# A change to a kernel

A Trainium2 kernel in raw Bass. Each change is traced through the code before it is run; then its result is given, and at the end why.

## The inputs

From the reference program:

~~~python
kernel_name = 'mk_decoder_preln_d1_seqx_r8_0d26a7'
~~~

The reference program's inputs, by name, type and shape:

~~~text
x: float32 [4, 256, 256]
ctx_1024: float32 [4, 256, 128]
L0_attn_q_w: float32 [256, 256]
L0_attn_q_b: float32 [256]
L0_attn_k_w: float32 [256, 256]
L0_attn_k_b: float32 [256]
L0_attn_v_w: float32 [256, 256]
L0_attn_v_b: float32 [256]
L0_attn_o_w: float32 [256, 256]
L0_attn_o_b: float32 [256]
L0_xattn_Wq: float32 [128, 128]
L0_xattn_bq: float32 [128]
L0_xattn_Wk: float32 [128, 128]
L0_xattn_bk: float32 [128]
L0_ffn_W1: float32 [1024, 256]
L0_ffn_W2: float32 [256, 1024]
L0_ffn_W3: float32 [1024, 256]
~~~

## The kernel

This version passes the check below. Parts that the changes do not touch are left out, as marked.

~~~python
# ... lines 1 to 8 stand in the diff
    TOK, D = x.shape
    T = TOK // P
    B = 4
    S = TOK // B
    G, TG = 2, T // 2
    N = TG * P
    K = D // P
    HD = 16
    HC = P // HD
    H = w1T.shape[1]
    J = H // P
    LN_EPS, Z_EPS = 1e-5, 1e-6
    RSQRT_SEED = 0x5F3759DF
# ... lines 22 to 24 left out
    ctx = ExitStack()
    with ctx:
        def sb(name, shape, dt=f32):
            return ctx.enter_context(nc.sbuf_tensor(name, shape, dt))
        def sem(name):
            return ctx.enter_context(nc.semaphore(name))
        res = sb("res", [P, T, D])
        ln = sb("ln", [P, T, D])
# ... lines 33 to 37 left out
        kvs = sb("kvs", [P, T, 2 * K, KVW])
        ctx_sb = sb("ctx_sb", [P, TOK])
        ek = ctx_sb[:, :].rearrange("p (t c) -> p t c", c=D)
        wqkv = [sb("wqkv_hi", [P, K, 3 * D], f32r), sb("wqkv_lo", [P, K, 3 * D], f32r)]
        wqkv_raw = kvs[:, :, :, :].rearrange("p t c w -> p (t c w)")[:, 0:K * 3 * D].rearrange(
            "p (k n) -> p k n", k=K)
        wo = sb("wo", [P, K, D])
        wxq = sb("wxq", [P, 2, P])
        xqk = sb("xqk", [P, B, 2, S])
        att = xqk
        attT = sb("attT", [P, B, K, S])
        w13_raw = sb("w13_raw", [P, 2, H])
        w13 = [sb("w13_hi", [P, 2, K, H], f32r), sb("w13_lo", [P, 2, K, H], f32r)]
        w2a = sb("w2a", [P, J, D])
        w2b = sb("w2b", [P, J, D])
        w2s = [sb("w2s_hi", [P, 2, D], f32r), sb("w2s_lo", [P, 2, D], f32r)]
        w2 = [sb("w2_hi", [P, J, D], f32r), sb("w2_lo", [P, J, D], f32r)]
        kvx = sb("kvx", [P, B, K, P + HC])
# ... lines 56 to 77 stand in the diff
        zs = sb("zs", [P, K, HC])
        rz = sb("rz", [P, K, HC])
        bank = [ctx.enter_context(nc.psum_tensor(f"bank{i}", [P, 512], f32)) for i in range(8)]
        ring_at = {"wide": 0, "up": 0, "late": 0}
        RINGS = {"wide": (0, 1, 2, 3, 4, 5, 6, 7), "up": (0, 1, 2), "late": (3, 4, 5)}
        ACC = (6, 7)
        where = {}
        before = {}
        last_in = [None] * 8
        def place(unit, ring):
            b = RINGS[ring][ring_at[ring] % len(RINGS[ring])] if isinstance(ring, str) else ring
# ... lines 89 to 101 stand in the diff
        xqk_done = sem("xqk_done")
        max_done = sem("max_done")
        exp_done = sem("exp_done")
        att_done = sem("att_done")
        attT_done = sem("attT_done")
# ... lines 107 to 114 left out
        attn_done = sem("attn_done")
        aT_done = sem("aT_done")
        xob_done = sem("xob_done")
        x1_done = sem("x1_done")
        x2_done = sem("x2_done")
        ready = sem("ready")
        wqkv_hi = sem("wqkv_hi_done")
        wqkv_lo = sem("wqkv_lo_done")
# ... lines 123 to 129 left out
        silu_done = sem("silu_done")
        hid_done = sem("hid_done")
        hid_hi = sem("hid_hi_done")
        hid_lo = sem("hid_lo_done")
        out_done = sem("out_done")
        stored = sem("stored")
        def emptied(unit):
            kind, n = unit
# ... lines 138 to 151 stand in the diff
            for j in range(J):
                place(("gate", g * J + j), "up")
# ... lines 154 to 160 stand in the diff
        def _(sp):
            def load(name, dst, src):
                sp.dma_start(dst, src).then_inc(loaded[name], 16)
# ... lines 164 to 172 stand in the diff
                for k in range(K):
                    n = 2 * i + k
                    if n >= 2:
                        sp.wait_ge(w13_lo, n - 1)
                        sp.wait_ge(w13_hi, n - 1)
                    load(f"{m}{k}", w13_raw[:, n % 2, :], w[k * P:(k + 1) * P, :])
            ot = tiles(out)
            for n in range(2 * G):
                sp.wait_ge(out_done, n + 1)
                sp.dma_start(ot[:, 2 * n:2 * n + 2, :], res[:, 2 * n:2 * n + 2, :]).then_inc(stored, 16)
# ... lines 183 to 195 stand in the diff
                nc.gpsimd.tensor_tensor(half, half, ob[:, :].unsqueeze(1).to_broadcast([P, TG, D]),
                                        ALU.add).then_inc(xob_done, 1)
            residual_bias(0)
            pool.wait_ge(loaded["w2"], 16)
            src, dst = w2a, w2b
            for s, step in enumerate((1, 2, 4)):
# ... lines 202 to 205 left out
                nc.gpsimd.tensor_tensor(o[:, :, 0, :], a[:, :, 0, :], a[:, :, 1, :], ALU.add).then_inc(fly, 1)
                nc.gpsimd.tensor_tensor(o[:, :, 1, :], a[:, :, 0, :], a[:, :, 1, :], ALU.subtract).then_inc(fly, 1)
                src, dst = dst, src
                if s == 0:
                    residual_bias(1)
            for n in range(4):
                pool.wait_ge(w2s_hi, n + 1)
                if n:
# ... lines 214 to 221 stand in the diff
                                                w13[0][:, m // 2, m % 2, :], ALU.subtract).then_inc(w13_lo, 1)
            for i in range(G * J):
                pool.wait_ge(hid_done, i + 1)
                pool.wait_ge(hid_hi, i + 1)
                if i >= 3:
                    pool.wait_ge(mm["down"], i - 2)
                nc.gpsimd.tensor_tensor(hs[1][:, i % 3, :], hid[:, i % 2, :], hs[0][:, i % 3, :],
                                        ALU.subtract).then_inc(hid_lo, 1)
        @block.scalar
# ... lines 231 to 258 stand in the diff
                                     ACT.Identity, bias=xqb[:, which:which + 1]).then_inc(xqk_done, 1)
            def softmax_exp(b):
                act.wait_ge(max_done, b + 1)
                for i in range(2):
                    last = nc.scalar.activation(att[:, b, i, :], bank[where["energy", b]][:, i * S:(i + 1) * S],
                                                ACT.Exp, bias=nmx[:, b, i:i + 1], accum_out=sums[:, b, i:i + 1])
                last.then_inc(exp_done, 1)
            def turn_hi(layer, n):
                act.wait_ge(mm[f"lnT{layer}"], n + 1)
                copy(lnT[0][:, n // 2, n % 2, :], bank[where[f"lnT{layer}", n]][:, :], turned_hi[layer])
# ... lines 269 to 274 stand in the diff
            def turn_att(b):
                act.wait_ge(mm["attT"], b + 1)
                copy(attT[:, b, :, :].rearrange("p k s -> p (k s)"), bank[where["attT", b]][:, :], attT_done)
# ... lines 278 to 284 stand in the diff
                g, m = n // 2, n % 2
                src = bank[where["q", n]][:, :]
                nc.scalar.activation(eq[:, m, :], src, ACT.Relu, scale=-1.0, bias=qbn[:, m:m + 1]).then_inc(q_clamped, 1)
                nc.scalar.activation(qp[:, g, m, :], src, ACT.Identity, bias=qb1[:, m:m + 1])
                act.wait_ge(q_clamped, n + 1)
                nc.scalar.activation(eq[:, m, :], eq[:, m, :], ACT.Exp, scale=-1.0).then_inc(q_exp, 1)
            def k_part(t):
                act.wait_ge(kv_done, t + 1)
                if t >= TG:
                    act.wait_ge(k_done, t - TG + 1)
                e = ek[:, t % TG, :]
                nc.scalar.activation(e.rearrange("p (k c) -> p k c", k=K), kvs[:, t, 0:K, 0:P],
                                     ACT.Relu, scale=-1.0, bias=one[:, 0:1]).then_inc(k_clamped, 1)
                act.wait_ge(k_clamped, t + 1)
                nc.scalar.activation(e, e, ACT.Exp, scale=-1.0).then_inc(k_exp, 1)
            def split_w13(m):
                act.wait_ge(loaded[("w10", "w11", "w30", "w31")[m]], 16)
                copy(w13[0][:, m // 2, m % 2, :], w13_raw[:, m % 2, :], w13_hi)
            def split_w2(n):
                act.wait_ge(fly, 6)
                if n:
                    act.wait_ge(mm["w2h"], n)
                    act.wait_ge(w2s_lo, n)
                copy(w2s[0][:, :, :], w2b[:, 2 * n:2 * n + 2, :], w2s_hi)
            def turned_w2(n):
                act.wait_ge(mm["w2h"], n + 1)
                nc.scalar.activation(w2[0][:, 2 * n:2 * n + 2, :].rearrange("p j d -> p (j d)"),
                                     bank[where["w2h", n]][:, :], ACT.Copy, scale=HAD_SCALE).then_inc(w2_hi, 1)
            def silu(i):
                act.wait_ge(mm["gate"], i + 1)
                if i >= 2:
                    act.wait_ge(hid_done, i - 1)
                nc.scalar.activation(gated[:, i % 2, :], bank[where["gate", i]][:, :], ACT.Silu).then_inc(silu_done, 1)
            def hidden_hi(i):
                act.wait_ge(hid_done, i + 1)
# ... lines 320 to 339 stand in the diff
            turn_att(1)
            q_parts(2)
# ... lines 342 to 376 stand in the diff
        def _(dve):
            links = [0]
            def link(ins):
                links[0] += 1
# ... lines 381 to 420 stand in the diff
                nc.vector.tensor_tensor(lnT[1][:, n // 2, n % 2, :], bank[where[f"lnT{layer}", n]][:, :],
                                        lnT[0][:, n // 2, n % 2, :].bitcast(f32),
                                        ALU.subtract).then_inc(turned_lo[layer], 1)
            def row_max(b):
                dve.wait_ge(mm["energy"], b + 1)
                nc.vector.reduce_max(nmx[:, b, :], bank[where["energy", b]][:, :].rearrange("p (i s) -> p i s", i=2),
                                     AX.X, negate=True).then_inc(max_done, 1)
            def softmax_norm(b):
                dve.wait_ge(exp_done, b + 1)
                link(nc.vector.reciprocal(rsum[:, b, :], sums[:, b, :]))
                settle()
                for i in range(2):
                    last = nc.vector.tensor_scalar(att[:, b, i, :], att[:, b, i, :], rsum[:, b, i:i + 1], None, ALU.mult)
                last.then_inc(att_done, 1)
# ... lines 435 to 438 left out
            def kv_bias(t):
                dve.wait_ge(mm["kv"], t + 1)
                nc.vector.tensor_tensor(kvs[:, t, :, 0:P], bank[where["kv", t]][:, :].rearrange("p (c w) -> p c w", w=P),
                                        kvb[:, :].rearrange("p (c w) -> p c w", w=P), ALU.add).then_inc(kv_done, 1)
            def k_elu(t):
                dve.wait_ge(k_exp, t + 1)
                k1 = kvs[:, t, 0:K, 0:P]
                nc.vector.tensor_tensor(k1, ek[:, t % TG, :].rearrange("p (k c) -> p k c", k=K), k1,
                                        ALU.max).then_inc(k_done, 1)
            def kv_blocks(b):
                dve.wait_ge(mm["kvm"], b + 1)
                src = bank[where["kvm", b]][:, 0:K * KVW].rearrange("p (k w) -> p k w", k=K)
                nc.vector.tensor_tensor(kvx[:, b, :, 0:P], src[:, :, 0:P],
                                        headmask.unsqueeze(1).to_broadcast([P, K, P]), ALU.mult)
                nc.vector.tensor_tensor(kvx[:, b, :, P:P + HC], src[:, :, P:P + 1].to_broadcast([P, K, HC]),
                                        headcols.unsqueeze(1).to_broadcast([P, K, HC]), ALU.mult).then_inc(kvx_done, 1)
            def attn_rows(t):
                dve.wait_ge(mm["attn"], t + 1)
                src = bank[where["attn", t]][:, 0:K * (P + HC)].rearrange("p (k w) -> p k w", k=K)
                link(nc.vector.tensor_scalar(zs[:, :, :], src[:, :, P:P + HC], Z_EPS, None, ALU.add))
                settle()
                link(nc.vector.reciprocal(rz[:, :, :], zs[:, :, :]))
                settle()
                nc.vector.tensor_tensor(ln[:, t, :].rearrange("p (k h e) -> p k h e", k=K, h=HC),
                                        src[:, :, 0:P].rearrange("p k (h e) -> p k h e", h=HC),
                                        rz[:, :, :].unsqueeze(3).to_broadcast([P, K, HC, HD]),
                                        ALU.mult).then_inc(attn_done, 1)
            def add_residual(kind, n, done):
                dve.wait_ge(mm[kind], n + 1)
                two = res[:, 2 * n:2 * n + 2, :].rearrange("p t c -> p (t c)")
                nc.vector.tensor_tensor(two, bank[where[kind, n]][:, :], two, ALU.add).then_inc(done, 1)
            def w2_low(n):
                dve.wait_ge(w2_hi, n + 1)
                dve.wait_ge(mm["w2h"], n + 1)
                nc.vector.scalar_tensor_tensor(out=w2[1][:, 2 * n:2 * n + 2, :].rearrange("p j d -> p (j d)"),
                                               in0=bank[where["w2h", n]][:, :], scalar=HAD_SCALE,
                                               in1=w2[0][:, 2 * n:2 * n + 2, :].rearrange("p j d -> p (j d)").bitcast(f32),
                                               op0=ALU.mult, op1=ALU.subtract).then_inc(w2_lo, 1)
            def hidden(i):
                dve.wait_ge(silu_done, i + 1)
                dve.wait_ge(mm["lin"], i + 1)
                if i >= 2:
                    dve.wait_ge(hid_hi, i - 1)
                    dve.wait_ge(hid_lo, i - 1)
                nc.vector.tensor_tensor(hid[:, i % 2, :], bank[where["lin", i]][:, :], gated[:, i % 2, :],
                                        ALU.mult).then_inc(hid_done, 1)
            def output(n):
# ... lines 486 to 530 stand in the diff
                    k_elu(t - 1)
            k_elu(T - 1)
# ... lines 533 to 564 stand in the diff
                    output(0)
                    output(1)
            output(2)
            output(3)
        @block.tensor
        def _(pe):
            def claim(*unit):
                if before[unit] is not None:
                    pe.wait_ge(*emptied(before[unit]))
                return bank[where[unit]]
            def cross_projection(n):
                h, which = n // 2, n % 2
# ... lines 577 to 585 stand in the diff
                ps = claim("energy", b)
                pe.wait_ge(xqk_done, 2 * (b // 2) + 2)
                for i in range(2):
# ... lines 589 to 603 stand in the diff
                ps = claim("attT", b)
                pe.wait_ge(att_done, b + 1)
                for k in range(K):
                    for i in range(2):
                        last = nc.tensor.transpose(ps[:, k * S + i * P:k * S + (i + 1) * P],
                                                   att[:, b, i, k * P:(k + 1) * P], ident)
                last.then_inc(mm["attT"], 1)
            def query(n):
# ... lines 612 to 615 left out
                pe.wait_ge(wqkv_lo, 1)
                for i, (wp, xp) in enumerate(PARTS):
                    for k in range(K):
                        last = nc.tensor.matmul(ps[:, :], wqkv[wp][:, k, m * P:(m + 1) * P], lnT[xp][:, g, k, :],
                                                start=(i == 0 and k == 0), stop=(i == 2 and k == K - 1))
                last.then_inc(mm["q"], 1)
# ... lines 622 to 628 stand in the diff
                                                start=(i == 0 and k == 0), stop=(i == 2 and k == K - 1))
                last.then_inc(mm["kv"], 1)
            def key_times_value(b):
                ps = claim("kvm", b)
# ... lines 633 to 637 left out
                last.then_inc(mm["kvm"], 1)
            def attention(t):
                g, r = t // TG, t % TG
                ps = claim("attn", t)
                pe.wait_ge(q_done, 2 * g + 2)
                pe.wait_ge(kvx_done, t // 2 + 1)
                W = P + HC
# ... lines 645 to 647 left out
                last.then_inc(mm["attn"], 1)
            def rows_times(stage, n, weights):
                ps = claim(stage, n)
                for i in range(2):
                    t = 2 * (n % 2) + i
                    for k in range(K):
                        last = nc.tensor.matmul(ps[:, i * D:(i + 1) * D], colT[:, n // 2, k, t * P:(t + 1) * P],
                                                weights(k), start=(k == 0), stop=(k == K - 1))
                last.then_inc(mm[stage], 1)
            def project(g):
                pe.wait_ge(aT_done, 2 * g + 2)
                pe.wait_ge(loaded["ow"], 16)
                for n in (2 * g, 2 * g + 1):
                    rows_times("o", n, lambda k: wo[:, k, :])
            def cross(g):
                pe.wait_ge(turned2, 2 * g + 2)
                pe.wait_ge(attT_done, 2 * g + 2)
                for n in (2 * g, 2 * g + 1):
# ... lines 666 to 672 stand in the diff
                    last = nc.tensor.matmul(ps[:, :], had_r[:, :], w2s[part][:, :, :].rearrange("p j d -> p (j d)"),
                                            start=(part == 1), stop=(part == 0))
                last.then_inc(mm["w2h"], 1)
            def up(i):
# ... lines 677 to 683 left out
                for which, stage in enumerate(("gate", "lin")):
                    ps = claim(stage, i)
                    for n, (wp, xp) in enumerate(PARTS):
# ... lines 687 to 690 left out
                    last.then_inc(mm[stage], 1)
            def down(i):
                g, j = i // J, i % J
                if j == 0:
                    for n in range(2):
                        claim("acc", 2 * g + n)
# ... lines 697 to 700 left out
                for t in range(TG):
                    ps = bank[ACC[t // 2]][:, (t % 2) * D:(t % 2 + 1) * D]
                    for n, (wp, xp) in enumerate(PARTS):
                        last = nc.tensor.matmul(ps, hs[xp][:, i % 3, t * P:(t + 1) * P], w2[wp][:, j, :],
# ... lines 705 to 722 stand in the diff
            key_times_value(1)
            query(2)
            query(3)
            for t in range(TG):
# ... lines 727 to 757 stand in the diff
            down(G * J - 1)
def kernel(**inputs):
    import numpy as np
    import concourse.bacc as bacc
    from concourse.bass_utils import run_bass_kernel_spmd
    P, HD, D = 128, 16, 256
    ones = np.ones((1, 1), np.float32)
    had = ones
# ... lines 766 to 786 stand in the diff
    aps = [nc.dram_tensor(n, v.shape, mybir.dt.float32, kind="ExternalInput").ap() for n, v in arrays.items()]
    out = nc.dram_tensor("out", (a["x"].size // D, D), mybir.dt.float32, kind="ExternalOutput").ap()
    decoder_layer(nc, *aps, out)
    r = run_bass_kernel_spmd(nc, [arrays], core_ids=[0])
    return r.results[0]["out"].reshape(a["x"].shape)
~~~

## The check

Each version is built for the chip and then run in the instruction-level simulator with its race detector on. The run must end, and the outputs must be finite and agree with the reference within bounds. A version can fail by a data race, a semaphore race, a deadlock, NaN or inf, wrong values, a read of memory that it has not written, or a refusal by the build. The simulator fills memory that was never written with NaN and refuses most reads of bytes that still belong to an earlier tile.

## Change 1, to the kernel above

~~~diff
--- before.py
+++ after.py
@@ -1,8 +1,7 @@
 import concourse.bass as bass
 from concourse import mybir
 from contextlib import ExitStack
-def decoder_layer(nc, x, ctxT, q_wT, k_wT, v_wT, o_wT, xq_wT, xk_wT, w1T, w3T, w2T,
-                  q_b, xq_b, xk_b, k_b, v_b, o_b, consts, out):
+def decoder_layer(nc, x, ctxT, q_wT, kv_wT, o_wT, xqk_wT, w1T, w3T, w2T, row_bias, cols, out):
     f32, f32r, i32 = mybir.dt.float32, mybir.dt.float32r, mybir.dt.int32
     ALU, ACT, AX = mybir.AluOpType, mybir.ActivationFunctionType, mybir.AxisListType
     P = 128
@@ -56,22 +55,22 @@
         gated = qp[:, 0, :, :]
         hid = qp[:, 1, :, :]
         hs = [sb("hid_hi", [P, 3, N], f32r), sb("hid_lo", [P, 3, N], f32r)]
-        kvb = sb("kvb", [P, 2 * D])
-        ob = sb("ob", [P, D])
-        qb = sb("qb", [P, K])
+        rowb = sb("rowb", [P, 3 * D])
+        kvb, ob = rowb[:, 0:2 * D], rowb[:, 2 * D:3 * D]
         qb1 = sb("qb1", [P, K])
-        xqb = sb("xqb", [P, 2])
-        cst = sb("cst", [P, 2 * P + P + HC])
+        cst = sb("cst", [P, 3 * P + HC + K + 2])
         ident, had, headmask = cst[:, 0:P], cst[:, P:2 * P], cst[:, 2 * P:3 * P]
         headcols = cst[:, 3 * P:3 * P + HC]
+        qb, xqb = cst[:, 3 * P + HC:3 * P + HC + K], cst[:, 3 * P + HC + K:3 * P + HC + K + 2]
         had_r = sb("had_r", [P, P], f32r)
         qbn = sb("qbn", [P, K])
         one = sb("one", [P, 1])
         stats = sb("stats", [P, TG, 6])
-        mv = sb("mv", [P, TG, 2])
+        mv = sb("mv", [P, 3, T, 2])
         ve = sb("ve", [P, TG])
         nt = sb("nt", [P, TG])
-        rstd = sb("rstd", [P, TG])
+        rstd = sb("rstd", [P, 3, T])
+        shift2 = sb("shift2", [P, T])
         nmx = sb("nmx", [P, B, 2])
         sums = sb("sums", [P, B, 2])
         rsum = sb("rsum", [P, B, 2])
@@ -89,13 +88,14 @@
             if isinstance(ring, str):
                 ring_at[ring] += 1
             where[unit], before[unit], last_in[b] = b, last_in[b], unit
-        DMA_NAMES = ("x0", "x1", "consts", "ctx", "wxq", "wxk", "qw", "kw", "vw", "w2", "ow", "w10", "w11",
-                     "w30", "w31", "qb", "xqb", "xkb", "kb", "vb", "ob")
+        DMA_NAMES = ("x0", "x1", "cols", "ctx", "wxqk", "qw", "kvw", "w2", "ow", "w10", "w11", "w30", "w31", "rowb")
         loaded = {n: sem("loaded_" + n) for n in DMA_NAMES}
         mm = {n: sem("mm_" + n) for n in ("xqk", "lnT0", "lnT1", "lnT2", "energy", "q", "kv", "kvm", "attn",
                                           "aT", "attT", "o", "xm", "w2h", "gate", "lin", "down")}
         chain = sem("dve_chain")
-        normed = [sem(f"normed{i}") for i in range(3)]
+        normed = {0: sem("ln1_rows"), 2: sem("ln3_rows")}
+        scale2 = sem("ln2_scale")
+        shifted2 = sem("ln2_shifted")
         turned_hi = {0: sem("ln1T_hi"), 2: sem("ln3T_hi")}
         turned_lo = {0: sem("ln1T_lo"), 2: sem("ln3T_lo")}
         turned2 = sem("ln2T")
@@ -138,14 +138,16 @@
             return {"xqk": xqk_done, "lnT0": turned_lo[0], "lnT1": turned2, "lnT2": turned_lo[2],
                     "energy": exp_done, "q": q_exp, "kv": kv_done, "kvm": kvx_done, "attn": attn_done,
                     "aT": aT_done, "attT": attT_done, "o": x1_done, "xm": x2_done, "w2h": w2_lo,
-                    "gate": silu_done, "lin": hid_done, "acc": out_done}[kind], n + 1
-        EARLY = ([("xqk", i) for i in range(4)] + [("lnT0", 0), ("lnT0", 1), ("energy", 0), ("energy", 1),
-                 ("q", 0), ("q", 1)] + [("kv", i) for i in range(4)] + [("energy", 2), ("energy", 3)]
-                 + [("lnT0", 2), ("lnT0", 3), ("attT", 0), ("attT", 1), ("kvm", 0), ("kvm", 1), ("q", 2), ("q", 3)]
+                    "gate": silu_done, "lin": hid_done, "acc": out_done}[kind], 2 * n + 2 if kind == "xm" else n + 1
+        EARLY = ([("xqk", 0), ("xqk", 1), ("lnT0", 0), ("lnT0", 1), ("xqk", 2), ("xqk", 3)]
+                 + [("energy", i) for i in range(4)]
+                 + [("lnT0", 2), ("lnT0", 3), ("q", 0), ("q", 1)] + [("kv", i) for i in range(4)]
+                 + [("attT", 0), ("attT", 1), ("kvm", 0), ("kvm", 1), ("q", 2), ("q", 3)]
                  + [("attn", i) for i in range(4)] + [("kv", i) for i in range(4, 8)] + [("aT", 0), ("aT", 1)]
-                 + [("attT", 2), ("attT", 3), ("o", 0), ("o", 1), ("kvm", 2), ("kvm", 3)]
-                 + [("attn", i) for i in range(4, 8)] + [("lnT1", 0), ("lnT1", 1), ("w2h", 0), ("w2h", 1), ("aT", 2), ("aT", 3)]
-                 + [("xm", 0), ("xm", 1), ("o", 2), ("o", 3), ("w2h", 2), ("w2h", 3), ("lnT2", 0), ("lnT2", 1)])
+                 + [("attT", 2), ("attT", 3), ("o", 0), ("o", 1), ("kvm", 2), ("kvm", 3), ("lnT1", 0), ("lnT1", 1)]
+                 + [("attn", i) for i in range(4, 8)] + [("xm", 0), ("xm", 1), ("aT", 2), ("aT", 3)]
+                 + [("w2h", i) for i in range(4)] + [("o", 2), ("o", 3), ("lnT2", 0), ("lnT2", 1),
+                 ("lnT1", 2), ("lnT1", 3)])
         for unit in EARLY:
             place(unit, "wide")
         for g in range(G):
@@ -154,7 +156,7 @@
                 place(("lin", g * J + j), "up")
             for i in range(2):
                 place(("acc", 2 * g + i), ACC[i])
-        for unit in (("lnT1", 2), ("lnT1", 3), ("xm", 2), ("xm", 3), ("lnT2", 2), ("lnT2", 3)):
+        for unit in (("xm", 2), ("xm", 3), ("lnT2", 2), ("lnT2", 3)):
             place(unit, "late")
         block = ctx.enter_context(nc.Block())
         @block.sync
@@ -164,9 +166,8 @@
             xt = tiles(x)
             load("x0", res[:, 0:TG, :], xt[:, 0:TG, :])
             load("qw", wqkv_raw[:, :, 0:D], q_wT.rearrange("(k p) n -> p k n", p=P))
-            load("kw", wqkv_raw[:, :, D:2 * D], k_wT.rearrange("(k p) n -> p k n", p=P))
-            load("vw", wqkv_raw[:, :, 2 * D:3 * D], v_wT.rearrange("(k p) n -> p k n", p=P))
             load("x1", res[:, TG:T, :], xt[:, TG:T, :])
+            load("kvw", wqkv_raw[:, :, D:3 * D], kv_wT.rearrange("(k p) n -> p k n", p=P))
             load("w2", w2a[:, :, :], w2T.rearrange("(j p) d -> p j d", p=P))
             load("ow", wo[:, :, :], o_wT.rearrange("(k p) n -> p k n", p=P))
             for i, (m, w) in enumerate((("w1", w1T), ("w3", w3T))):
@@ -183,13 +184,12 @@
             sp.wait_ge(stored, 2 * G * 16)
         @block.gpsimd
         def _(pool):
-            for i, n in enumerate(("qw", "kw", "vw")):
+            for i, (n, s) in enumerate((("qw", slice(0, D)), ("kvw", slice(D, 3 * D)))):
                 pool.wait_ge(loaded[n], 16)
                 pool.wait_ge(wqkv_hi, i + 1)
-                s = slice(i * D, (i + 1) * D)
                 nc.gpsimd.tensor_tensor(wqkv[1][:, :, s], wqkv_raw[:, :, s], wqkv[0][:, :, s],
                                         ALU.subtract).then_inc(wqkv_lo, 1)
-            pool.wait_ge(loaded["ob"], 16)
+            pool.wait_ge(loaded["rowb"], 16)
             def residual_bias(g):
                 pool.wait_ge(normed[0], TG * (g + 1))
                 half = res[:, g * TG:(g + 1) * TG, :]
@@ -214,8 +214,8 @@
                     pool.wait_ge(mm["w2h"], n)
                 nc.gpsimd.tensor_tensor(w2s[1][:, :, :], w2b[:, 2 * n:2 * n + 2, :], w2s[0][:, :, :],
                                         ALU.subtract).then_inc(w2s_lo, 1)
-                if n in (0, 2):
-                    for m in (n, n + 1):
+                if n in (1, 3):
+                    for m in (n - 1, n):
                         pool.wait_ge(loaded[("w10", "w11", "w30", "w31")[m]], 16)
                         pool.wait_ge(w13_hi, m + 1)
                         nc.gpsimd.tensor_tensor(w13[1][:, m // 2, m % 2, :], w13_raw[:, m % 2, :],
@@ -231,28 +231,20 @@
         def _(act):
             def load(name, dst, src):
                 act.dma_start(dst, src).then_inc(loaded[name], 16)
+            load("wxqk", wxq[:, :, :], xqk_wT.rearrange("c (w d) -> c w d", w=2))
             load("ctx", ctx_sb[:, :], ctxT)
-            load("wxq", wxq[:, 0, :], xq_wT)
-            load("wxk", wxq[:, 1, :], xk_wT)
-            load("xqb", xqb[:, 0:1], xq_b)
-            load("xkb", xqb[:, 1:2], xk_b)
-            load("consts", cst[:, :], consts)
-            load("qb", qb[:, :], q_b)
-            load("kb", kvb[:, 0:D], k_b.partition_broadcast(P))
-            load("vb", kvb[:, D:2 * D], v_b.partition_broadcast(P))
-            load("ob", ob[:, :], o_b.partition_broadcast(P))
+            load("cols", cst[:, :], cols)
+            load("rowb", rowb[:, :], row_bias.partition_broadcast(P))
             def copy(dst, src, done):
                 nc.scalar.activation(dst, src, ACT.Copy).then_inc(done, 1)
-            def split_qkv():
-                for i, n in enumerate(("qw", "kw", "vw")):
-                    act.wait_ge(loaded[n], 16)
-                    s = slice(i * D, (i + 1) * D)
-                    copy(wqkv[0][:, :, s], wqkv_raw[:, :, s], wqkv_hi)
+            def split_qkv(i):
+                n, part = (("qw", slice(0, D)), ("kvw", slice(D, 3 * D)))[i]
+                act.wait_ge(loaded[n], 16)
+                copy(wqkv[0][:, :, part], wqkv_raw[:, :, part], wqkv_hi)
             def cross_projection(n):
                 act.wait_ge(mm["xqk"], n + 1)
                 if n == 0:
-                    act.wait_ge(loaded["xqb"], 16)
-                    act.wait_ge(loaded["xkb"], 16)
+                    act.wait_ge(loaded["cols"], 16)
                 h, which = n // 2, n % 2
                 nc.scalar.activation(xqk[:, 2 * h:2 * h + 2, which, :],
                                      bank[where["xqk", n]][:, :].rearrange("p (b s) -> p b s", b=2),
@@ -269,6 +261,11 @@
             def turn_2(n):
                 act.wait_ge(mm["lnT1"], n + 1)
                 copy(colT[:, n // 2, n % 2, :], bank[where["lnT1", n]][:, :], turned2)
+            def shift_rows(g):
+                act.wait_ge(scale2, g + 1)
+                for t in range(g * TG, (g + 1) * TG):
+                    nc.scalar.activation(ln[:, t, :], res[:, t, :], ACT.Identity,
+                                         bias=shift2[:, t:t + 1]).then_inc(shifted2, 1)
             def turn_attn(n):
                 act.wait_ge(mm["aT"], n + 1)
                 copy(colT[:, n // 2, n % 2, :], bank[where["aT", n]][:, :], aT_done)
@@ -278,7 +275,6 @@
             def q_parts(n):
                 act.wait_ge(mm["q"], n + 1)
                 if n == 0:
-                    act.wait_ge(loaded["qb"], 16)
                     act.wait_ge(ready, 1)
                 if n >= 2:
                     act.wait_ge(q_done, n - 1)
@@ -320,20 +316,22 @@
                 if i >= 3:
                     act.wait_ge(mm["down"], i - 2)
                 copy(hs[0][:, i % 3, :], hid[:, i % 2, :], hid_hi)
-            act.wait_ge(ready, 1)
-            split_qkv()
-            for n in range(4):
-                cross_projection(n)
+            split_qkv(0)
+            cross_projection(0)
+            cross_projection(1)
             turn_hi(0, 0)
             turn_hi(0, 1)
+            cross_projection(2)
+            cross_projection(3)
+            split_qkv(1)
+            turn_hi(0, 2)
+            turn_hi(0, 3)
             softmax_exp(0)
             softmax_exp(1)
             q_parts(0)
             q_parts(1)
             for t in range(TG):
                 k_part(t)
-            turn_hi(0, 2)
-            turn_hi(0, 3)
             softmax_exp(2)
             softmax_exp(3)
             turn_att(0)
@@ -342,35 +340,36 @@
             q_parts(3)
             split_w13(0)
             split_w13(1)
+            turn_attn(0)
+            turn_attn(1)
             for t in range(TG, T):
                 k_part(t)
-            turn_attn(0)
-            turn_attn(1)
             turn_att(2)
             turn_att(3)
-            split_w2(0)
             turn_2(0)
             turn_2(1)
+            shift_rows(0)
+            split_w2(0)
+            turn_attn(2)
+            turn_attn(3)
             turned_w2(0)
             split_w2(1)
             turned_w2(1)
             split_w2(2)
-            turn_attn(2)
-            turn_attn(3)
-            split_w13(2)
-            split_w13(3)
             turned_w2(2)
             split_w2(3)
             turned_w2(3)
+            split_w13(2)
+            split_w13(3)
             turn_hi(2, 0)
             turn_hi(2, 1)
+            turn_2(2)
+            turn_2(3)
+            shift_rows(1)
             for i in range(G * J):
                 silu(i)
                 hidden_hi(i)
-                if i == 1:
-                    turn_2(2)
-                    turn_2(3)
-                if i == 5:
+                if i == 4:
                     turn_hi(2, 2)
                     turn_hi(2, 3)
         @block.vector
@@ -381,40 +380,56 @@
                 ins.then_inc(chain, 1)
             def settle():
                 dve.wait_ge(chain, links[0])
-            def layernorm(layer, g):
-                t0 = g * TG
-                for t in range(TG):
-                    if layer == 0 and t == 0:
+            def row_scales(layer, g):
+                own = slice(g * TG, (g + 1) * TG)
+                for t in range(g * TG, (g + 1) * TG):
+                    if layer == 0 and t % TG == 0:
                         dve.wait_ge(loaded[f"x{g}"], 16)
                     if layer == 1 and t % 2 == 0:
-                        dve.wait_ge(x1_done, 2 * g + t // 2 + 1)
-                    if layer == 2 and t % 2 == 0:
-                        dve.wait_ge(x2_done, 2 * g + t // 2 + 1)
-                    link(nc.vector.bn_stats(stats[:, t, :], res[:, t0 + t, :]))
+                        dve.wait_ge(x1_done, t // 2 + 1)
+                    if layer == 2:
+                        dve.wait_ge(x2_done, t + 1)
+                    link(nc.vector.bn_stats(stats[:, t % TG, :], res[:, t, :]))
                 settle()
-                for t in range(TG):
-                    link(nc.vector.bn_aggr(mv[:, t, :], stats[:, t, :]))
+                for t in range(g * TG, (g + 1) * TG):
+                    link(nc.vector.bn_aggr(mv[:, layer, t, :], stats[:, t % TG, :]))
                 settle()
-                link(nc.vector.tensor_scalar(ve[:, :], mv[:, :, 1], LN_EPS, None, ALU.add))
+                link(nc.vector.tensor_scalar(ve[:, :], mv[:, layer, own, 1], LN_EPS, None, ALU.add))
                 settle()
+                y = rstd[:, layer, own]
                 link(nc.vector.tensor_scalar(nt[:, :].bitcast(i32), ve[:, :].bitcast(i32), 1, None,
                                              ALU.logical_shift_right))
                 settle()
-                link(nc.vector.tensor_scalar(rstd[:, :].bitcast(i32), nt[:, :].bitcast(i32), -1, RSQRT_SEED,
+                link(nc.vector.tensor_scalar(y.bitcast(i32), nt[:, :].bitcast(i32), -1, RSQRT_SEED,
                                              ALU.mult, ALU.add))
                 settle()
                 for _ in range(3):
-                    link(nc.vector.tensor_tensor(nt[:, :], rstd[:, :], rstd[:, :], ALU.mult))
+                    link(nc.vector.tensor_tensor(nt[:, :], y, y, ALU.mult))
                     settle()
                     link(nc.vector.scalar_tensor_tensor(out=nt[:, :], in0=nt[:, :], scalar=-0.5, in1=ve[:, :],
                                                         op0=ALU.mult, op1=ALU.mult))
                     settle()
-                    link(nc.vector.scalar_tensor_tensor(out=rstd[:, :], in0=nt[:, :], scalar=1.5, in1=rstd[:, :],
+                    link(nc.vector.scalar_tensor_tensor(out=y, in0=nt[:, :], scalar=1.5, in1=y,
                                                         op0=ALU.add, op1=ALU.mult))
                     settle()
-                for t in range(TG):
-                    nc.vector.tensor_scalar(ln[:, t0 + t, :], res[:, t0 + t, :], mv[:, t, 0:1], rstd[:, t:t + 1],
+            def layernorm(layer, g):
+                row_scales(layer, g)
+                for t in range(g * TG, (g + 1) * TG):
+                    nc.vector.tensor_scalar(ln[:, t, :], res[:, t, :], mv[:, layer, t, 0:1], rstd[:, layer, t:t + 1],
                                             ALU.subtract, ALU.mult).then_inc(normed[layer], 1)
+            def scale_2(g):
+                row_scales(1, g)
+                own = slice(g * TG, (g + 1) * TG)
+                nc.vector.scalar_tensor_tensor(out=shift2[:, own], in0=mv[:, 1, own, 0], scalar=-1.0,
+                                               in1=rstd[:, 1, own], op0=ALU.mult, op1=ALU.mult).then_inc(scale2, 1)
+            def add_cross(n):
+                dve.wait_ge(mm["xm"], n + 1)
+                for i in range(2):
+                    t = 2 * n + i
+                    dve.wait_ge(shifted2, t + 1)
+                    nc.vector.scalar_tensor_tensor(out=res[:, t, :], in0=bank[where["xm", n]][:, i * D:(i + 1) * D],
+                                                   scalar=rstd[:, 1, t:t + 1], in1=ln[:, t, :],
+                                                   op0=ALU.mult, op1=ALU.add).then_inc(x2_done, 1)
             def turn_lo(layer, n):
                 dve.wait_ge(turned_hi[layer], n + 1)
                 dve.wait_ge(mm[f"lnT{layer}"], n + 1)
@@ -486,45 +501,43 @@
                 dve.wait_ge(mm["down"], J * (n // 2 + 1))
                 two = res[:, 2 * n:2 * n + 2, :].rearrange("p t c -> p (t c)")
                 nc.vector.tensor_tensor(two, bank[where["acc", n]][:, :], two, ALU.add).then_inc(out_done, 1)
-            dve.wait_ge(loaded["qb"], 16)
+            layernorm(0, 0)
+            dve.wait_ge(loaded["cols"], 16)
             link(nc.vector.memset(one[:, :], 1.0))
-            link(nc.vector.tensor_scalar(qbn[:, :], qb[:, :], -1.0, None, ALU.mult))
-            nc.vector.tensor_scalar(qb1[:, :], qb[:, :], 1.0, None, ALU.add).then_inc(ready, 1)
-            layernorm(0, 0)
-            dve.wait_ge(loaded["consts"], 16)
-            nc.vector.tensor_copy(had_r[:, :], had).then_inc(ready, 1)
-            dve.wait_ge(loaded["kb"], 16)
-            dve.wait_ge(loaded["vb"], 16)
+            link(nc.vector.tensor_copy(had_r[:, :], had))
+            link(nc.vector.tensor_scalar(qbn[:, :], qb, -1.0, None, ALU.mult))
+            nc.vector.tensor_scalar(qb1[:, :], qb, 1.0, None, ALU.add).then_inc(ready, 1)
+            dve.wait_ge(loaded["rowb"], 16)
             link(nc.vector.tensor_scalar(kvb[:, 0:D], kvb[:, 0:D], 1.0, None, ALU.add))
-            settle()
+            layernorm(0, 1)
             turn_lo(0, 0)
             turn_lo(0, 1)
             row_max(0)
             row_max(1)
-            softmax_norm(0)
-            softmax_norm(1)
+            turn_lo(0, 2)
+            turn_lo(0, 3)
+            row_max(2)
+            row_max(3)
             q_elu(0)
             q_elu(1)
-            dve.wait_ge(wqkv_lo, 3)
+            dve.wait_ge(wqkv_lo, 2)
             link(nc.vector.memset(kvs[:, :, K:2 * K, P:P + 1], 1.0))
+            settle()
             for t in range(TG):
                 kv_bias(t)
                 if t:
                     k_elu(t - 1)
             k_elu(TG - 1)
-            layernorm(0, 1)
-            turn_lo(0, 2)
-            turn_lo(0, 3)
-            row_max(2)
-            row_max(3)
+            softmax_norm(0)
+            softmax_norm(1)
             kv_blocks(0)
             kv_blocks(1)
             softmax_norm(2)
             softmax_norm(3)
+            for t in range(TG):
+                attn_rows(t)
             q_elu(2)
             q_elu(3)
-            for t in range(TG):
-                attn_rows(t)
             for t in range(TG, T):
                 kv_bias(t)
                 if t > TG:
@@ -533,32 +546,30 @@
             dve.wait_ge(xob_done, 1)
             add_residual("o", 0, x1_done)
             add_residual("o", 1, x1_done)
-            layernorm(1, 0)
             kv_blocks(2)
             kv_blocks(3)
+            scale_2(0)
             for t in range(TG, T):
                 attn_rows(t)
-            w2_low(0)
-            w2_low(1)
-            add_residual("xm", 0, x2_done)
-            add_residual("xm", 1, x2_done)
+            add_cross(0)
+            add_cross(1)
             layernorm(2, 0)
+            for n in range(4):
+                w2_low(n)
             dve.wait_ge(xob_done, 2)
             add_residual("o", 2, x1_done)
             add_residual("o", 3, x1_done)
-            w2_low(2)
-            w2_low(3)
             turn_lo(2, 0)
             turn_lo(2, 1)
-            layernorm(1, 1)
+            scale_2(1)
             for i in range(G * J):
                 hidden(i)
+                if i == 1:
+                    add_cross(2)
+                    add_cross(3)
                 if i == 2:
-                    add_residual("xm", 2, x2_done)
-                    add_residual("xm", 3, x2_done)
-                if i == 3:
                     layernorm(2, 1)
-                if i == 5:
+                if i == 4:
                     turn_lo(2, 2)
                     turn_lo(2, 3)
                 if i == J + 1:
@@ -577,9 +588,7 @@
                 ps = claim("xqk", n)
                 if n == 0:
                     pe.wait_ge(loaded["ctx"], 16)
-                    pe.wait_ge(loaded["wxq"], 16)
-                if n == 1:
-                    pe.wait_ge(loaded["wxk"], 16)
+                    pe.wait_ge(loaded["wxqk"], 16)
                 nc.tensor.matmul(ps[:, :], wxq[:, which, :], ctx_sb[:, h * N:(h + 1) * N],
                                  start=True, stop=True).then_inc(mm["xqk"], 1)
             def energy(b):
@@ -589,15 +598,15 @@
                     last = nc.tensor.matmul(ps[:, i * S:(i + 1) * S], xqk[:, b, 0, i * P:(i + 1) * P], xqk[:, b, 1, :],
                                             start=True, stop=True)
                 last.then_inc(mm["energy"], 1)
-            def turn_rows(stage, g, rows_done):
+            def turn_rows(stage, g, rows, rows_done, tiles_a_count=1):
                 pair = [claim(stage, 2 * g + c) for c in range(K)]
                 if stage == "lnT0" and g == 0:
-                    pe.wait_ge(loaded["consts"], 16)
+                    pe.wait_ge(loaded["cols"], 16)
                 for t in range(TG):
-                    pe.wait_ge(rows_done, g * TG + t + 1)
+                    pe.wait_ge(rows_done, (g * TG + t) // tiles_a_count + 1)
                     for c in range(K):
                         last = nc.tensor.transpose(pair[c][:, t * P:(t + 1) * P],
-                                                   ln[:, g * TG + t, c * P:(c + 1) * P], ident)
+                                                   rows[:, g * TG + t, c * P:(c + 1) * P], ident)
                         if t == TG - 1:
                             last.then_inc(mm[stage], 1)
             def turn_att(b):
@@ -622,7 +631,7 @@
             def key_value(t):
                 g, r = t // TG, t % TG
                 ps = claim("kv", t)
-                pe.wait_ge(wqkv_lo, 3)
+                pe.wait_ge(wqkv_lo, 2)
                 for i, (wp, xp) in enumerate(PARTS):
                     for k in range(K):
                         last = nc.tensor.matmul(ps[:, :], lnT[xp][:, g, k, r * P:(r + 1) * P], wqkv[wp][:, k, D:3 * D],
@@ -666,7 +675,7 @@
                     rows_times("xm", n, lambda k: attT[:, n, k, :])
             def hadamard(n):
                 ps = claim("w2h", n)
-                pe.wait_ge(ready, 2)
+                pe.wait_ge(ready, 1)
                 pe.wait_ge(w2s_hi, n + 1)
                 pe.wait_ge(w2s_lo, n + 1)
                 for part in (1, 0):
@@ -705,18 +714,18 @@
                                                 start=(j == 0 and n == 0 and t % 2 == 0),
                                                 stop=(j == J - 1 and n == 2 and t % 2 == 1), skip_group_check=True)
                 last.then_inc(mm["down"], 1)
-            for n in range(4):
-                cross_projection(n)
-            turn_rows("lnT0", 0, normed[0])
-            energy(0)
-            energy(1)
+            cross_projection(0)
+            cross_projection(1)
+            turn_rows("lnT0", 0, ln, normed[0])
+            cross_projection(2)
+            cross_projection(3)
+            for b in range(B):
+                energy(b)
+            turn_rows("lnT0", 1, ln, normed[0])
             query(0)
             query(1)
             for t in range(TG):
                 key_value(t)
-            energy(2)
-            energy(3)
-            turn_rows("lnT0", 1, normed[0])
             turn_att(0)
             turn_att(1)
             key_times_value(0)
@@ -727,31 +736,28 @@
                 attention(t)
             for t in range(TG, T):
                 key_value(t)
-            turn_rows("aT", 0, attn_done)
+            turn_rows("aT", 0, ln, attn_done)
             turn_att(2)
             turn_att(3)
             project(0)
             key_times_value(2)
             key_times_value(3)
+            turn_rows("lnT1", 0, res, x1_done, 2)
             for t in range(TG, T):
                 attention(t)
-            turn_rows("lnT1", 0, normed[1])
-            hadamard(0)
-            hadamard(1)
-            turn_rows("aT", 1, attn_done)
             cross(0)
+            turn_rows("aT", 1, ln, attn_done)
+            for n in range(4):
+                hadamard(n)
             project(1)
-            hadamard(2)
-            hadamard(3)
-            turn_rows("lnT2", 0, normed[2])
+            turn_rows("lnT2", 0, ln, normed[2])
+            turn_rows("lnT1", 1, res, x1_done, 2)
             for i in range(G * J):
                 up(i)
-                if i == 1:
-                    turn_rows("lnT1", 1, normed[1])
-                if i == 2:
+                if i == 0:
                     cross(1)
-                if i == 5:
-                    turn_rows("lnT2", 1, normed[2])
+                if i == 4:
+                    turn_rows("lnT2", 1, ln, normed[2])
                 if i >= 2:
                     down(i - 2)
             down(G * J - 2)
@@ -766,21 +772,22 @@
     while had.shape[0] < P:
         had = np.block([[had, had], [had, -had]])
     heads = np.arange(P) // HD
-    consts = np.concatenate([
+    a = {n: np.asarray(v) for n, v in inputs.items()}
+    cols = np.concatenate([
         np.eye(P, dtype=np.float32), had.astype(np.float32),
         (heads[:, None] == heads[None, :]).astype(np.float32),
-        (heads[:, None] == np.arange(P // HD)[None, :]).astype(np.float32)], axis=1)
-    a = {n: np.asarray(v) for n, v in inputs.items()}
+        (heads[:, None] == np.arange(P // HD)[None, :]).astype(np.float32),
+        a["L0_attn_q_b"].reshape(-1, P).T, a["L0_xattn_bq"].reshape(P, 1), a["L0_xattn_bk"].reshape(P, 1)], axis=1)
     arrays = {
         "x": a["x"].reshape(-1, D),
         "ctxT": a["ctx_1024"].reshape(-1, P).T,
-        "q_wT": a["L0_attn_q_w"].T, "k_wT": a["L0_attn_k_w"].T, "v_wT": a["L0_attn_v_w"].T, "o_wT": a["L0_attn_o_w"].T,
-        "xq_wT": a["L0_xattn_Wq"].T, "xk_wT": a["L0_xattn_Wk"].T,
+        "q_wT": a["L0_attn_q_w"].T,
+        "kv_wT": np.concatenate([a["L0_attn_k_w"].T, a["L0_attn_v_w"].T], axis=1),
+        "o_wT": a["L0_attn_o_w"].T,
+        "xqk_wT": np.concatenate([a["L0_xattn_Wq"].T, a["L0_xattn_Wk"].T], axis=1),
         "w1T": a["L0_ffn_W1"].T, "w3T": a["L0_ffn_W3"].T, "w2T": a["L0_ffn_W2"].T,
-        "q_b": a["L0_attn_q_b"].reshape(-1, P).T,
-        "xq_b": a["L0_xattn_bq"].reshape(P, 1), "xk_b": a["L0_xattn_bk"].reshape(P, 1),
-        "k_b": a["L0_attn_k_b"], "v_b": a["L0_attn_v_b"], "o_b": a["L0_attn_o_b"],
-        "consts": consts,
+        "row_bias": np.concatenate([a["L0_attn_k_b"], a["L0_attn_v_b"], a["L0_attn_o_b"]]),
+        "cols": cols,
     }
     arrays = {n: np.ascontiguousarray(v) for n, v in arrays.items()}
     nc = bacc.Bacc("TRN2", target_bir_lowering=False, num_devices=1)
~~~

### Trace

1. Hunks in order.
 - Signature and `arrays`: k/v weights merged into `kv_wT`, xq/xk into `xqk_wT`, three row biases into `row_bias`, constants and column biases into `cols`.
 - Buffers: `rowb` with views `kvb`, `ob`; `cst` widened with views `qb`, `xqb`; `mv` and `rstd` per layer; new `shift2`.
 - Semaphores: fewer `loaded`; `normed` becomes a dict; new `scale2`, `shifted2`.
 - `emptied`: "xm" now needs `2 * n + 2`. `EARLY` reordered: xqk 2,3 after lnT0 0,1; all four energies together; lnT1 2,3 moved into the wide ring.
 - sp and Pool: "kvw" replaces two loads; Pool's w13 low split moves to n = 1, 3.
 - ACT: `split_qkv(i)`, new `shift_rows`, reordered main list.
 - DVE: `row_scales`, `scale_2`, `add_cross`, reordered main list.
 - PE: `turn_rows` takes `rows` and `tiles_a_count`; lnT1 transposes `res`; order changed.

2. Views. `kvb[:, 0:D] + 1` on DVE follows `dve.wait_ge(loaded["rowb"], 16)`; Pool reads only columns 2D:3D, after its own wait on rowb. `xqb` on ACT follows `act.wait_ge(loaded["cols"], 16)`; `ident` on PE follows the same wait in `turn_rows("lnT0", 0)`. The removed `settle()` after the kvb add is covered by the settles in `layernorm(0, 1)`, which count that link. Every reader is behind a wait.

3. `had_r`: is it ready when `hadamard` waits only `ready` 1? The copy precedes the `qb1` instruction carrying the increment, on the same DVE queue. The Trainium skill's ScalarE/VectorE/GpSimdE rule in the PSUM page calls these queues strict FIFO, and the earlier `one` and `qbn` writes sit in front of the same increment. Nothing open.

4. Algebra of the cross layer. PE now forms res·attᵀ, and each att row sums to 1 after `softmax_norm`, so LN(res)·attᵀ = rstd·(res·attᵀ) − mean·rstd. `shift2` is mean·(−1)·rstd; `shift_rows` gives ln = res + shift2; `add_cross` gives xm·rstd + ln. The residual is included, so the values agree.

5. Hazards on `ln`, `res`, `colT`. `shift_rows(0)` writes ln 0..3 after `turn_attn(1)` saw mm aT = 2, so PE has read them. `add_cross` overwrites res tile t after `shifted2 >= t + 1` and after mm xm, which follows the lnT1 transposes on PE. colT half 0 is rewritten after mm lnT1, which follows `project(0)` on PE. For x1_done, `(g*TG+t)//2+1` gives 1,1,2,2 and then 3,3,4,4, matching one increment per two tiles. For x2_done, eight increments give xm 0 → 2 and xm 3 → 8. Ordered.

6. Bank slots. `place` uses eight banks in turn for "wide". Counting the new `EARLY` list: xqk0, xqk1 take banks 0, 1; lnT0 0,1 take 2, 3; xqk2, xqk3 take 4, 5; energy 0,1 take 6, 7; energy 2,3 are units 8, 9, banks 0, 1; lnT0 2,3 take 2, 3; q0, q1 take 4, 5; kv0, kv1 take 6, 7; kv2, kv3 are units 16, 17, banks 0, 1. Hence `before[("kv", 2)]` = ("energy", 2) and `before[("kv", 3)]` = ("energy", 3). The PE program issues units in this same order, so the ring alone is consistent.

7. Does the consumer order on ACT release these banks in time? `emptied(("energy", 2))` is `exp_done, 3`. `claim("kv", 2)` therefore makes PE wait `exp_done >= 3`. `exp_done` rises by one per `softmax_exp(b)`, issued in order 0, 1, 2, 3. The new ACT list after the splits and turns is: `softmax_exp(0)`, `softmax_exp(1)`, `q_parts(0)`, `q_parts(1)`, then `for t in range(TG): k_part(t)`, and only after that `softmax_exp(2)`, `softmax_exp(3)`. TG is 4, since `EARLY` pairs kv 0..3 and kv 4..7.

8. Running it by hand.
 - After `softmax_exp(1)`, exp_done = 2. PE issues kv0 (bank 6, needs exp_done 1) and kv1 (bank 7, needs 2).
 - PE reaches `key_value(2)`: claim of bank 0 needs exp_done 3. PE stops.
 - DVE `kv_bias(0)`, `kv_bias(1)` bring kv_done to 2; `kv_bias(2)` needs mm kv = 3. DVE stops there.
 - ACT `k_part(0)` and `k_part(1)` pass on kv_done 1 and 2; `k_part(2)` executes `act.wait_ge(kv_done, t + 1)`, that is 3, and stops. `softmax_exp(2)` stands behind it on the same in-order queue.
 The circle is PE → exp_done 3 → ACT → kv_done 3 → DVE → mm kv 3 → PE.

9. Can another increment break the circle? `exp_done` is raised only by `softmax_exp`; `kv_done` only by `kv_bias`; mm kv only by `key_value`. `claim` and `emptied` are printed whole, so no left-out line offers another release. In the old placement kv 0..3 took banks 2..5, last held by xqk 2,3 and lnT0 0,1, and energy 2,3 came after kv, so no kv waited on a later exponential. The regrouping of energies is what ties them.

10. Anything earlier? Before the stop, raw weights aliasing `kvs` are guarded by `wqkv_lo` 2 ahead of the memset, and a `settle()` follows it before `kv_bias`. `att` aliasing `xqk` is written by `softmax_exp(b)` only after mm energy through max_done. ek over `ctx_sb` is written after kv_done, past all four cross projections on PE. New operands are plain SBUF or PSUM reads by DVE and ACT, legal for them.

11. The new arithmetic and row handling look sound, but the circular wait in step 8 holds on every schedule, since it depends only on each engine's program order and the fixed bank map. The expected failure is a hang with PE at `key_value(2)`, ACT at `k_part(2)` and DVE at `kv_bias(2)`.

Verdict before the run: it deadlocks (chance of passing: 3 in 100).

### Result

The version deadlocked.

~~~text
DeadlockException: Deadlock detected!
simulate(): machine quiescent with 30 timeline(s) still parked — deadlock:
  core 0 I-1054: parked on SemWait { wait: SyncWait { sync_type: semaphore, id: 143, ant_name: Some("exp_done"), wait_mode: sem_ge_imm, wait_value: Some(3), wait_reg: None }, receive_overhead_ns: 12 }
  core 0 I-234: parked on SemWait { wait: SyncWait { sync_type: semaphore, id: 150, ant_name: Some("kv_done"), wait_mode: sem_ge_imm, wait_value: Some(3), wait_reg: None }, receive_overhead_ns: 8 }
  core 0 I-563: parked on SemWait { wait: SyncWait { sync_type: semaphore, id: 120, ant_name: Some("mm_kv"), wait_mode: sem_ge_imm, wait_value: Some(3), wait_reg: None }, receive_overhead_ns: 7 }
[cut]
~~~

## Trying a fix

Steps 7 and 8 found this fault. The message confirms their circle: `exp_done` parked at 3, `kv_done` at 3 and `mm_kv` at 3; the rest is cut. A repair must put `softmax_exp(2)` and `softmax_exp(3)` ahead of `k_part(2)` on ACT, which keeps the grouped energies.

~~~diff
--- before.py
+++ after.py
@@ -331,8 +331,8 @@
             q_parts(0)
             q_parts(1)
+            softmax_exp(2)
+            softmax_exp(3)
             for t in range(TG):
                 k_part(t)
-            softmax_exp(2)
-            softmax_exp(3)
             turn_att(0)
             turn_att(1)
~~~

Exponentials 2 and 3 need only `max_done` 3 and 4, and `row_max` precedes every `kv_bias` on DVE, so banks 0 and 1 are released before any key part. `kv` 0 to 3 can then all issue. No count or space changes. Walking the later bank claims and engine lists shows no second circle. What remains is a race or a value fault in the new cross layer, or a wait in left-out lines, that the early stop hid. Chance of passing: 88 in 100.

The patched version passed the check.

The run confirms that the reordered ACT list removes the circle and that no second fault shows in the simulator; the patched version was not run on a chip. The patch cures the fault by order alone and adds no wait. It gives up running `k_part(0)` to `k_part(3)` before the last two exponentials, which now stand in front of them. The sentence before the run that the repair must put both exponentials ahead of `k_part(2)` is too strict: `claim("kv", 3)` is the one that needs `exp_done` 4, so `softmax_exp(3)` need only stand ahead of `k_part(3)`. The ACT list is also not the only place to mend: energies 2 and 3 alone could be moved back behind `kv` 0 to 3 in `EARLY`, with the PE order to match, but that would give up the grouped energies.

## Why change 1 failed

The deciding rule comes from the code: `claim` makes a unit wait for the previous holder of its bank, and each engine meets its waits in program order, so the engine that releases that holder must not first wait for the new unit's result. The old `EARLY` protected these lines by placing energies 2 and 3 after `kv` 0 to 3. A chip would hang too (not run); the Trainium skill's page on debugging hangs names unsatisfiable semaphore waits as a cause.

The trace in hindsight. Steps 6 to 8 decided it: the bank count, then the hand run. Recounted, energies 2 and 3 are placements 8 and 9 counting from zero, and kv 2 and 3 are 16 and 17, all on banks 0 and 1. Step 9's account of the old placement, banks 2 to 5, also holds. That the patched version passed with only the ACT order changed supports the closings in steps 2 to 5 and 10 in the simulator, and settles nothing about the chip there.

To carry over. When a change reorders units in a rotating PSUM bank list, recompute each unit's previous holder of its bank, and check that the engine releasing that holder does so before any of its own waits that depend on the new unit.
